# A change to a kernel

A Trainium2 kernel in raw Bass for eight cores. Each change is traced through the code before it is run; then its result is given, and at the end why.

## The inputs

From the reference program:

~~~python
kernel_name = 'mk_adj_resnorm_d2_adj_r2_3b35c4'
~~~

The reference program's inputs, by name, type and shape, before any split over the cores:

~~~text
x: float32 [8192, 128]
adj: float32 [8192, 8192]
L0_gnn_W: float32 [128, 128]
L1_gnn_W: float32 [128, 256]
L1_gnn_b: float32 [128]
~~~

## The kernel

This version passes the check below. Parts that the changes do not touch are left out, as marked.

~~~python
from contextlib import ExitStack
import numpy as np
import concourse.bass as bass
from concourse import mybir
F32 = mybir.dt.float32
I32 = mybir.dt.int32
U32 = mybir.dt.uint32
BF16 = mybir.dt.bfloat16
ALU = mybir.AluOpType
ACT = mybir.ActivationFunctionType
X_AXIS = mybir.AxisListType.X
P = 128
CORES = 8
N = 8192
D = 128
NT = N // P
OWN = N // CORES
OWN_TILES = OWN // P
NEEDED_TILES = 13
TILES = OWN_TILES + NEEDED_TILES
BANK = 512
EXT = 2
FEAT = D + EXT
ROW_FEAT = FEAT + 1
BITS = 16
FOLDED = N // BITS
MASK_PARTS = 2
# ... lines 28 to 35 left out
EDGE_TILES = 5
TILE_SLOTS = 3
UNUSED = 8 * 128
COLUMN_BIAS = 127 * FOLDED
TOP_BIT = -(1 << 23)
PAY = 5
LIST_PAY = 3
LIST_SLOTS = 3 * TOP
ROW_SLOTS = 3
PAIR = 2
UNITS = [(t, min(t + PAIR, TILES)) for t in range(0, TILES, PAIR)]
OWN_UNITS = OWN_TILES // PAIR
# ... lines 48 to 54 stand in the diff
LISTS = ((1, (OWN_TILES, OWN_TILES + 4)), (OWN_UNITS - 1, (OWN_TILES + 4, TILES)))
GROUP_ROOM = 8
# ... lines 57 to 66 stand in the diff
QUARTERS = 4
# ... lines 68 to 78 stand in the diff
DEN_EPS = 1e-10
CLIP = float(np.float32(1.0) - np.float32(EPS))
ATANH_CLIP = float(np.arctanh(np.float64(np.float32(CLIP))))
SERIES_BELOW = 0.25
# ... lines 83 to 85 left out
def build(nc, adj, adj_own, columns, own_columns, x, own_x, x_t, diag_in, w0, w1_t, bias, own_ids, out):
    with ExitStack() as ctx:
# ... lines 88 to 91 left out
        def sem(name):
            return ctx.enter_context(nc.semaphore(name))
        f0 = nc.dram_tensor("f0", (N, ROW_FEAT), F32, kind="Internal").ap()
        x1_all = nc.dram_tensor("x1_all", (N, D), F32, kind="Internal").ap()
# ... lines 96 to 101 stand in the diff
        x1_own = x_rows[:, 0:OWN_TILES]
        feats = shared[:, 0:NT * ROW_FEAT].rearrange("p (t f) -> p t f", f=ROW_FEAT)
        sums = sb("sums", [P, RING, ROW_FEAT])
        squares = sb("squares", [P, GROUP_ROOM, D])
        scratch = squares[:].rearrange("p t d -> p (t d)")
        words = sb("words", [P, TILES, FOUND])
        fixed = sb("fixed", [P, PAIR, FOUND], I32)
        span_base = sb("span_base", [P, PAIR, FOUND])
        group_1 = fixed[:].bitcast(F32)
        exponent = sb("exponent", [P, PAIR, FOUND], I32)
        top_bit = sb("top_bit", [P, PAIR, FOUND], I32)
        rest = sb("rest", [P, PAIR, FOUND])
# ... lines 114 to 146 left out
        diag = sb("diag", [P, NT])
# ... lines 148 to 167 left out
        before = sb("before", [P, P])
        fold_weights = sb("fold_weights", [P, BITS, P], BF16)
# ... lines 170 to 178 left out
        st0 = weighted[:].rearrange("p e r -> p (e r)")[:, 0:12 * NT].rearrange("p (c t) -> p c t", t=NT)
        scale = st0[:, 6]
        trouble = sb("trouble", [P, 5 + len(LISTS)])
        all_rest = scratch[:, 0:TILES * FOUND]
        all_top = onehots[:].rearrange("p s l -> p (s l)").bitcast(F32)[:, 0:TILES * FOUND]
# ... lines 184 to 189 left out
        no_weights = fold_weights[:, 0]
        p_fold = ps("p_fold", [P, 2 * BANK])
        p_h = ps("p_h", [P, OWN])
        p_pack = ps("p_pack", [P, BANK])
        p_late = ps("p_late", [P, 2 * BANK])
# ... lines 195 to 201 stand in the diff
        fold_weights_ready = sem("fold_weights_ready")
        weights_landed = sem("weights_landed")
        diag_landed = sem("diag_landed")
        linear_weights_landed = sem("linear_weights_landed")
        own_ids_landed = sem("own_ids_landed")
        x_cols_landed = [sem(f"x_cols_landed{q}") for q in range(QUARTERS)]
        mx_ready = sem("mx_ready")
        mx_copied = sem("mx_copied")
        x_squared = sem("x_squared")
        x_norms_added = sem("x_norms_added")
        mx_squared = sem("mx_squared")
        setup_norms_sq = sem("setup_norms_sq")
        setup_norms = sem("setup_norms")
        setup_ratio = sem("setup_ratio")
        setup_log = sem("setup_log")
        setup_angle = sem("setup_angle")
# ... lines 218 to 223 stand in the diff
        row_landed = [sem(f"row_landed{s}") for s in range(ROW_SLOTS)]
        mask_ready = sem("mask_ready")
        mask_folded = sem("mask_folded")
        words_found = sem("words_found")
        counts_ready = sem("counts_ready")
        prefix_ready = sem("prefix_ready")
# ... lines 230 to 252 left out
        dve_step = sem("dve_step")
# ... lines 254 to 301 left out
            def done(self, dve, instruction):
                self.n += 1
                instruction.then_inc(self.step, 1)
                dve.wait_ge(self.step, self.n)
        def wide(stat, width=D):
            return stat.unsqueeze(2).to_broadcast([P, stat.shape[1], width])
        def fused(result, a, scalar, b, op_a, op_b):
            return nc.vector.scalar_tensor_tensor(out=result, in0=a, scalar=scalar, in1=b, op0=op_a, op1=op_b)
        def artanh(dve, steps, c, ratio_out, ratio_sem):
            num, den = ratio_out
            steps.done(dve, nc.vector.tensor_scalar(den, c, -1.0, 1.0, ALU.mult, ALU.add))
            steps.done(dve, nc.vector.reciprocal(den, den))
            fused(num, c, 1.0, den, ALU.add, ALU.mult).then_inc(ratio_sem, 1)
        def artanh_series(dve, steps, c, t, result):
            steps.done(dve, nc.vector.tensor_tensor(t, c, c, ALU.mult))
            steps.done(dve, nc.vector.tensor_scalar(result, t, SERIES[0], None, ALU.mult))
            for coefficient in SERIES[1:]:
                steps.done(dve, fused(result, result, coefficient, t, ALU.add, ALU.mult))
            steps.done(dve, fused(result, result, 1.0, c, ALU.add, ALU.mult))
        def artanh_end(dve, steps, c, log, t2, result):
            steps.done(dve, fused(t2, log, -0.5, t2, ALU.mult, ALU.add))
            steps.done(dve, fused(t2, c, SERIES_BELOW, t2, ALU.is_lt, ALU.mult))
            steps.done(dve, fused(result, log, 0.5, t2, ALU.mult, ALU.add))
        def refine_root(dve, steps, square, root, t):
            steps.done(dve, nc.vector.reciprocal(t, root))
            steps.done(dve, fused(t, t, 0.5, square, ALU.mult, ALU.mult))
            steps.done(dve, fused(root, root, 0.5, t, ALU.mult, ALU.add))
        def moments(dve, steps, data, mean, var, var_sem):
# ... lines 330 to 340 left out
            nc.vector.tensor_scalar(var, var, 1.0 / D, EPS, ALU.mult, ALU.add).then_inc(var_sem, 1)
        def normalize(dve, steps, data, mean, var, std, t1, tile, factor=None):
# ... lines 343 to 346 left out
            for t in range(data.shape[1]):
                last = nc.vector.tensor_scalar(tile(t), data[:, t], mean[:, t:t + 1], t1[:, t:t + 1],
                                               ALU.subtract, ALU.mult)
            return last
        class Nodes:
            def __init__(self, sems, n, at, x):
                self.sems, self.n, self.tiles = sems, n, at.stop - at.start
# ... lines 354 to 361 left out
            def two_mean(self, dve, steps):
# ... lines 363 to 372 left out
                for k, (floor, op) in enumerate(((1.0, ALU.mult), (0.0, ALU.max))):
                    for t in range(self.tiles):
                        i = nc.vector.scalar_tensor_tensor(out=squares[:, t], in0=self.a[:, t], scalar=floor,
                                                           in1=self.a[:, t], op0=op, op1=ALU.mult,
                                                           accum_out=self.squared[:, k, t:t + 1])
# ... lines 378 to 383 left out
            def artanh_begin(self, dve, steps):
# ... lines 385 to 388 left out
                artanh(dve, steps, self.clipped, (self.log, self.s1), self.sems.ratio_ready)
# ... lines 390 to 404 left out
            def tanh_relu(self, act):
                act.wait_ge(self.sems.relu_norm, self.n)
                nc.scalar.activation(self.tanh, self.relu_norm, ACT.Tanh).then_inc(self.sems.relu_tanh, 1)
# ... lines 408 to 423 left out
        def half_tiles(h):
            return slice(h * OWN_TILES // HALVES, (h + 1) * OWN_TILES // HALVES)
        def store(engine, ready, h, stored):
            engine.wait_ge(ready, h + 1)
            tiles = half_tiles(h)
            engine.dma_start(out.rearrange("(t p) d -> p t d", p=P)[:, tiles], y_out[:, tiles]).then_inc(stored, 16)
# ... lines 430 to 432 left out
            k = t - OWN_TILES
            return (first_held[:, k] if k < FIRST_ROOM else last_held[:, k - FIRST_ROOM]), columns_landed[k], 16
        groups = [Nodes(sparse, n + 1, ring(a, b), x_rows[:, a:b]) for n, (a, b) in enumerate(GROUPS)]
# ... lines 436 to 441 stand in the diff
            return x_rows[:, t]
        def edge_tiles(u):
            a, b = UNITS[u]
            return EDGE_TILES if b - a == PAIR else TILE_SLOTS
        def gathers_of(u):
            a, b = UNITS[u]
# ... lines 448 to 455 left out
        def _(sp):
            sp.dma_start(ids[:, 0:OWN_TILES], own_ids).then_inc(own_ids_landed, 16)
            sp.dma_start(w0_sb[:], w0).then_inc(weights_landed, 16)
            sp.dma_start(diag[:], diag_in).then_inc(diag_landed, 16)
            for q in range(QUARTERS):
                part = slice(q * (N // QUARTERS), (q + 1) * (N // QUARTERS))
                sp.dma_start(x_cols[:, part], x_t[:, part]).then_inc(x_cols_landed[q], 16)
            def load_row(t):
                if t >= ROW_SLOTS:
                    sp.wait_ge(mask_ready, MASK_PARTS * (t - ROW_SLOTS + 1))
                sp.dma_start(rows[:, t % ROW_SLOTS], adj_own[t * P:(t + 1) * P])\
                    .then_inc(own_row_landed[t % ROW_SLOTS], 16)
            for t in range(EARLY_LOADS):
                load_row(t)
            sp.dma_start(x_rows[:, 0:OWN_TILES], own_x.rearrange("(t p) d -> p t d", p=P)).then_inc(own_x_landed, 16)
            sp.dma_start(w1_sb[:], w1_t.rearrange("(c p) o -> p c o", p=P)).then_inc(linear_weights_landed, 16)
            sp.dma_start(bias_sb[:], bias).then_inc(linear_weights_landed, 16)
# ... lines 473 to 479 stand in the diff
                load_row(t)
# ... lines 481 to 486 stand in the diff
            sp.wait_ge(y_stored, 16 * HALVES)
        @block.gpsimd
        def _(pool):
            def load_row(t):
                if t >= ROW_SLOTS:
                    pool.wait_ge(mask_ready, MASK_PARTS * (t - ROW_SLOTS + 1))
                gather(pool, rows[:, t % ROW_SLOTS], adj, ids[:, t:t + 1], row_landed[t % ROW_SLOTS])
# ... lines 494 to 518 left out
            def load_columns(t):
                to, landed, _ = columns_of(t)
                last = TILES - 1 - (TILES - 1 - (t >= OWN_TILES + FIRST_ROOM)) % ROW_SLOTS
                pool.wait_ge(mask_ready, MASK_PARTS * (last + 1))
# ... lines 523 to 527 left out
            for to, pattern, step in ((iota_all, [[1, PAIR * P]], 0), (lane, [[1, 1]], 1), (span_index, [[1, SPAN]], 0)):
                nc.gpsimd.iota(to[:], pattern=pattern, base=0, channel_multiplier=step,
                               allow_small_or_imprecise_dtypes=True).then_inc(consts_ready, 1)
            nc.gpsimd.iota(span_base[:], pattern=[[0, PAIR], [SPAN, SPANS], [0, TOP]], base=1, channel_multiplier=0,
                           allow_small_or_imprecise_dtypes=True).then_inc(consts_ready, 1)
            nc.gpsimd.iota(pos_base[:], pattern=[[ROOM, PAIR], [1, SLOTS]], base=UNUSED, channel_multiplier=0,
                           allow_small_or_imprecise_dtypes=True).then_inc(consts_ready, 1)
            nc.gpsimd.iota(row_base[:], pattern=[[0, len(UNITS)], [P, PAIR]], base=1, channel_multiplier=1,
                           allow_small_or_imprecise_dtypes=True).then_inc(consts_ready, 1)
            pool.wait_ge(ident_zeroed, 2)
            nc.gpsimd.affine_select(out=ident[:], in_=ident[:], compare_op=ALU.not_equal, fill=1.0, base=0,
# ... lines 539 to 544 stand in the diff
                    if part == 0:
                        pool.wait_ge(feats_stored, 16 * QUARTERS)
                    load_edges(part // 2, part % 2)
                    parts = part + 1
                for n, (_, (first, _)) in enumerate(LISTS):
# ... lines 550 to 552 left out
            for part in range(parts, 2 * len(UNITS) - 4):
                load_edges(part // 2, part % 2)
# ... lines 555 to 562 left out
            def general_nodes():
                pool.dma_start(feats, f0.rearrange("(t p) f -> p t f", p=P)).then_inc(g_feats_landed, 16)
# ... lines 565 to 568 left out
                with pool.Fori(0, NT):
# ... lines 570 to 575 left out
                    nc.gpsimd.tensor_tensor(all_ids[:], all_ids[:], step_ids[:], ALU.add).then_inc(g_ids_moved, 1)
# ... lines 577 to 587 left out
            def general_columns():
                nc.gpsimd.tensor_copy(all_ids[:], lane[:]).then_inc(g_ids_ready, 1)
                pool.wait_ge(g_ids_ready, 3)
                with pool.Fori(0, NT):
# ... lines 592 to 594 left out
                    nc.gpsimd.tensor_tensor(all_ids[:], all_ids[:], step_ids[:], ALU.add).then_inc(g_ids_moved, 1)
# ... lines 596 to 620 left out
        def _(pe):
            def features(c):
                if c % (CHUNKS // QUARTERS) == 0:
                    pe.wait_ge(x_cols_landed[c // (CHUNKS // QUARTERS)], 16)
                if c >= len(banks):
                    pe.wait_ge(mx_copied, c - len(banks) + 1)
                for t in range(CHUNK_TILES):
                    mm = pe.matmul(banks[c % len(banks)][:, t * D:(t + 1) * D],
                                   x_cols[:, c * BANK + t * P:c * BANK + (t + 1) * P], w0_sb[:],
                                   start=True, stop=True)
                mm.then_inc(mx_ready, 1)
            def x_norms(c):
                pe.wait_ge(x_squared, c + 1)
                for t in range(CHUNK_TILES):
                    at = c * CHUNK_TILES + t
                    mm = pe.matmul(p_norms[:, at:at + 1], x_sq[:, c % 2, t * P:(t + 1) * P], ones[:, 0:1],
                                   start=True, stop=True)
                mm.then_inc(x_norms_added, 1)
            def fold_part(t, part):
                folded = fold_banks[t % 2][:, 0:FOLDED]
                if part == 0:
                    if t > 1:
                        pe.wait_ge(words_found, t - 1)
                    pe.matmul(folded.rearrange("p (s i) -> p s i", i=SPAN), index_weight[:],
# ... lines 645 to 651 stand in the diff
                for part in range(MASK_PARTS):
                    fold_part(t, part)
            def prefix(u):
                a, b = UNITS[u]
                pe.wait_ge(counts_ready, u + 1)
                pe.matmul(p_pack[:, 0:b - a], before[:], count[:, a:b], start=True, stop=True).then_inc(prefix_ready, 1)
            def pack(u):
                a, b = UNITS[u]
                slots = SLOTS * (b - a)
                for s in range(slots):
                    if s % SLOTS == 0:
                        pe.wait_ge(onehots_ready, a + s // SLOTS + 1)
                    mm = pe.matmul(p_pack[:, PAIR:PAIR + EDGE_TILES * PAY], packed_onehot[:, s],
                                   payload[:, s].rearrange("p e c -> p (e c)"), start=s == 0, stop=s == slots - 1)
                mm.then_inc(edges_packed, 1)
            def add_flags(u):
                n = next(n for n, (last, _) in enumerate(LISTS) if u <= last)
                first = LISTS[n - 1][0] + 1 if n else 0
                pe.wait_ge(flags_onehots_ready, u + 1)
                for e in range(EDGE_TILES):
                    mm = pe.matmul(p_flags[:, n * NT:(n + 1) * NT], flag_lo[:, e], flag_hi[:, e],
                                   start=u == first and e == 0, stop=u == LISTS[n][0] and e == EDGE_TILES - 1)
                mm.then_inc(flags_added, 1)
# ... lines 675 to 678 left out
            def pack_list(n):
                a, b = LISTS[n][1]
                pe.wait_ge(list_onehots_ready, n + 1)
                for s in range(LIST_SLOTS):
                    mm = pe.matmul(p_list[:, 1:1 + LIST_PAY * (b - a)].rearrange("p (a b) -> p a b", a=LIST_PAY),
                                   onehots[:, s], list_pay[:, :, s, 0:b - a], start=s == 0, stop=s == LIST_SLOTS - 1)
                mm.then_inc(list_packed, 1)
            def add_edges(u):
# ... lines 687 to 690 left out
                for k in range(b - a):
                    for e in range(TILE_SLOTS):
                        mm = pe.matmul(p_sums[:, k * FEAT:(k + 1) * FEAT], weighted[:, k * TILE_SLOTS + e],
                                       edge_feat[:, u % EDGE_UNITS, 2 * k + e, 0:FEAT],
                                       start=e == 0, stop=e == TILE_SLOTS - 1)
                mm.then_inc(sums_ready, 1)
# ... lines 697 to 710 left out
            def turn_own(ready):
                pe.wait_ge(x1_ready, 1)
                for t in range(OWN_TILES):
                    mm = pe.transpose(p_late[:, t * P:(t + 1) * P], x1_own[:, t], ident[:])
                mm.then_inc(ready, 1)
# ... lines 716 to 723 left out
            def linear_sums(sems, h):
                pe.wait_ge(sems.h_copied, h + 1)
                for t in range(OWN_TILES)[half_tiles(h)]:
                    mm = pe.matmul(p_late[:, t * D:(t + 1) * D], h_t[:, t * P:(t + 1) * P], w1_sb[:, 1],
                                   start=False, stop=(t + 1) % (OWN_TILES // HALVES) == 0)
                mm.then_inc(sems.linear_ready, 1)
            pe.wait_ge(weights_landed, 16)
            pe.wait_ge(consts_ready, CONSTS)
            for c in range(CHUNKS):
                features(c)
                if c:
# ... lines 735 to 765 stand in the diff
            for v in SUMMED_LAST[:-1]:
                add_edges(v)
            pe.wait_ge(linear_weights_landed, 32)
# ... lines 769 to 773 left out
            for h in range(HALVES):
                for t in range(*GROUPS[-1]):
                    if h and t == GROUPS[-1][0] + BETWEEN:
                        linear_sums(sparse_linear, h - 1)
                    mm = add_half(t, h)
                mm.then_inc(sparse_linear.h_ready, 1)
# ... lines 780 to 783 left out
            def general_nodes():
                pe.wait_ge(g_feats_landed, 16)
                with pe.Fori(0, NT):
                    pe.wait_ge(g_row_landed, 16)
                    for c in range(CHUNKS):
                        for k in range(CHUNK_TILES):
                            at = (c * CHUNK_TILES + k) * P
                            mm = pe.transpose(fold_banks[c % 2][:, k * P:(k + 1) * P], rows[:, 0, at:at + P], ident[:])
                        mm.then_inc(g_turned, 1)
                        pe.wait_ge(g_turned_copied, c + 1)
                        for k in range(CHUNK_TILES):
                            mm = pe.matmul(p_sums[:, 0:FEAT], turned[:, c % 2, k * P:(k + 1) * P],
                                           feats[:, c * CHUNK_TILES + k, 0:FEAT], start=c == 0 and k == 0,
                                           stop=c == CHUNKS - 1 and k == CHUNK_TILES - 1)
                    mm.then_inc(g_sums_ready, 1)
# ... lines 799 to 829 left out
        def _(act):
            def mask_row(t, part):
                span = slice(part * N // MASK_PARTS, (part + 1) * N // MASK_PARTS)
                if part == 0:
                    if t < OWN_TILES:
# ... lines 835 to 843 stand in the diff
                    act.wait_ge(x_cols_landed[c // (CHUNKS // QUARTERS)], 16)
                if c >= 2:
                    act.wait_ge(x_norms_added, c - 1)
# ... lines 847 to 849 left out
                act.wait_ge(x_squared, c + 1)
                nc.scalar.activation(feats[:, c * CHUNK_TILES:(c + 1) * CHUNK_TILES, 0:D],
                                     banks[c % len(banks)].rearrange("p (t d) -> p t d", d=D), ACT.Copy)\
# ... lines 853 to 864 stand in the diff
            def scale_features(c):
                for t in range(c * CHUNK_TILES, (c + 1) * CHUNK_TILES):
                    i = nc.scalar.activation(feats[:, t, 0:D], feats[:, t, 0:D], ACT.Copy, scale=scale[:, t:t + 1])
                i.then_inc(act_scaled, 1)
            stages = [lambda g: g.root_norms(act), lambda g: g.log_ratio(act), lambda g: g.tanh_relu(act),
                      lambda g: g.root_var(act)]
            def stages_at(place):
                for n, first in enumerate(begin):
# ... lines 873 to 878 stand in the diff
                    scale_features(c)
            def copy_x1t(sems):
                act.wait_ge(sems.x1t_ready, 1)
                nc.scalar.activation(x1_t, p_late[:], ACT.Copy).then_inc(sems.x1t_copied, 1)
            for u in range((begin[-1] + STAGES - 1 + ACT_BEHIND) // PLACES + 1):
                for k in range(PAIR):
                    t = u * PAIR + k
                    for part in range(MASK_PARTS):
                        if EARLY_MASKS <= t < TILES:
                            mask_row(t, part)
                        if t == TILES - 1 and part == MASK_PARTS - 1:
                            act.wait_ge(mask_ready, MASK_PARTS * (t + 1))
                            copy_x1t(sparse_linear)
                        stages_at(PLACES * u + MASK_PARTS * k + part)
            def last_steps(sems):
                for h in range(HALVES):
                    act.wait_ge(sems.h_ready, h + 1)
                    part = slice(h * BANK, (h + 1) * BANK)
                    nc.scalar.activation(h_t[:, part], p_h[:, part], ACT.Copy).then_inc(sems.h_copied, 1)
# ... lines 898 to 908 left out
            def general_nodes():
                with act.Fori(0, NT):
# ... lines 911 to 914 left out
                    nc.scalar.activation(sums[:, 0, 0:FEAT], p_sums[:, 0:FEAT], ACT.Copy).then_inc(g_sums_copied, 1)
# ... lines 916 to 929 left out
        def _(dve):
# ... lines 931 to 938 left out
            v.tensor_copy(row_pay[:, :, 0], row_base[:, 0:TILES])
            v.tensor_scalar(row_key[:, 0:OWN_TILES], ids[:, 0:OWN_TILES], float(COLUMN_BIAS + 1), None, ALU.add)
# ... lines 941 to 944 left out
            done(v.tensor_tensor(from_own[:], iota[:, 0:NT], row_pay[:, 0:1, 1].to_broadcast([P, NT]), ALU.subtract))
            done(fused(others[:], from_own[:], float(OWN_TILES - 1), from_own[:], ALU.subtract, ALU.mult))
            done(v.tensor_scalar(others[:], others[:], 0.0, None, ALU.is_gt))
            def find(t):
                dve.wait_ge(mask_folded, MASK_PARTS * (t + 1))
# ... lines 950 to 1004 stand in the diff
                word = words[:, a:b]
                dve.wait_ge(words_found, b)
                done(v.tensor_scalar(fixed[:, 0:T], word, float(INDEX), None, ALU.mult))
                done(v.tensor_scalar(fixed[:, 0:T], fixed[:, 0:T], SPAN - 1, None, ALU.bitwise_and))
                v.tensor_tensor(group_1[:, 0:T], fixed[:, 0:T], span_base[:, 0:T], ALU.add)
                v.tensor_scalar(exponent[:, 0:T], word.bitcast(I32), 23, None, ALU.logical_shift_right)
                done(v.tensor_scalar(top_bit[:, 0:T], word.bitcast(I32), TOP_BIT, None, ALU.bitwise_and))
                done(v.tensor_tensor(rest[:, 0:T], word, top_bit[:, 0:T].bitcast(F32), ALU.subtract))
                fused(candidates[:, 0:T, 0:FOUND], exponent[:, 0:T], float(FOLDED), group_1[:, 0:T], ALU.mult, ALU.add)
                done(v.tensor_scalar(top_bit[:, 0:T], rest[:, 0:T].bitcast(I32), 23, None, ALU.logical_shift_right))
                done(fused(candidates[:, 0:T, FOUND:], top_bit[:, 0:T], float(FOLDED), group_1[:, 0:T],
                           ALU.mult, ALU.add))
                for k in range(T):
                    i = fused(candidates[:, k], candidates[:, k], row_key[:, a + k:a + k + 1], candidates[:, k],
                              ALU.not_equal, ALU.mult)
                done(i)
                for k in range(T):
                    i = v.max(best[:, a + k, 0:TOP], candidates[:, k])
                done(i)
                for k in range(T):
                    i = v.match_replace(candidates[:, k], best[:, a + k, 0:TOP], candidates[:, k], 0.0)
                done(i)
                for k in range(T):
                    i = v.max(best[:, a + k, TOP:], candidates[:, k])
                done(i)
                done(v.tensor_scalar(cols[:, 0:T], best[:, a:b, 0:SLOTS], float(COLUMN_BIAS), 0.0,
                                     ALU.subtract, ALU.max))
                done(v.tensor_scalar(used[:, 0:T], cols[:, 0:T], 1.0, None, ALU.min))
                v.tensor_reduce(count[:, a:b], used[:, 0:T], X_AXIS, ALU.add).then_inc(counts_ready, 1)
            def pack(u):
                a, b = UNITS[u]
                T = b - a
                S = T * SLOTS
                vals = packed_vals[:, 0:S].rearrange("p (t s) c -> p t s c", s=SLOTS)
                done(fused(pos[:, 0:T], used[:, 0:T], -float(UNUSED), pos_base[:, 0:T], ALU.mult, ALU.add))
                v.tensor_copy(vals[:, :, :, 2:PAY], row_pay[:, a:b].unsqueeze(2).to_broadcast([P, T, SLOTS, PAY - 2]))
                done(v.tensor_copy(vals[:, :, :, 0], cols[:, 0:T]))
                done(v.tensor_tensor(vals[:, :, :, 1], cols[:, 0:T], vals[:, :, :, 0], ALU.subtract))
                dve.wait_ge(prefix_ready, u + 1)
                first = p_pack[:, 0:T]
                v.tensor_tensor(ends[:, a:b], first, count[:, a:b], ALU.add)
                done(v.tensor_tensor(pos[:, 0:T], pos[:, 0:T], wide(first, SLOTS), ALU.add))
                for k in range(T):
                    i = fused(over[:, k], pos[:, k], float(ROOM * (k + 1)), pos[:, k], ALU.is_ge, ALU.mult)
                done(i)
                done(v.tensor_tensor(pos_i[:, 0:T], over[:, 0:T], pos[:, 0:T], ALU.add))
                positions = pos_i[:, 0:T].rearrange("p t s -> p (t s)")
                v.tensor_scalar(slot_i[:, 0:S], positions, 7, None, ALU.logical_shift_right)
                done(v.tensor_scalar(lane_i[:, 0:S], positions, P - 1, None, ALU.bitwise_and))
                done(v.tensor_tensor(slot_hot[:, 0:S], wide(slot_i[:, 0:S], EDGE_TILES),
                                     iota[:, 0:EDGE_TILES].unsqueeze(1).to_broadcast([P, S, EDGE_TILES]), ALU.is_equal))
                done(v.tensor_tensor(payload[:, 0:S], slot_hot[:, 0:S].unsqueeze(3).to_broadcast([P, S, EDGE_TILES, PAY]),
                                     packed_vals[:, 0:S].unsqueeze(2).to_broadcast([P, S, EDGE_TILES, PAY]), ALU.mult))
                for k in range(T):
                    some = slice(k * SLOTS, (k + 1) * SLOTS)
                    v.tensor_tensor(packed_onehot[:, some], wide(lane_i[:, some], P),
                                    iota[:].unsqueeze(1).to_broadcast([P, SLOTS, P]), ALU.is_equal)\
                        .then_inc(onehots_ready, 1)
            def point(u):
                dve.wait_ge(edges_packed, u + 1)
                done(v.tensor_copy(edges[:, u].rearrange("p e c -> p (e c)"), p_pack[:, PAIR:PAIR + EDGE_TILES * PAY]))
                fused(node_i[:], edges[:, u, :, 3], float(P), edges[:, u, :, 4], ALU.mult, ALU.add)
                done(v.tensor_tensor(col_1[:], edges[:, u, :, 0], edges[:, u, :, 1], ALU.add))
                v.tensor_scalar(edges[:, u, :, 2], edges[:, u, :, 2], 1.0, None, ALU.subtract)
                v.tensor_scalar(node_i[:], node_i[:], N.bit_length() - 1, None, ALU.logical_shift_left)
                done(v.tensor_scalar(col_i[:, u], col_1[:], -1.0, 0.0, ALU.add, ALU.max))
                v.tensor_tensor(flat_i[:, u], node_i[:], col_i[:, u], ALU.bitwise_or).then_inc(edges_ready, 1)
                if u < OWN_UNITS:
                    if u:
                        dve.wait_ge(flags_added, u)
                    v.tensor_scalar(flag_lo_i[:, 0:EDGE_TILES], col_i[:, u], P - 1, None, ALU.bitwise_and)
                    done(v.tensor_scalar(flag_hi_i[:, 0:EDGE_TILES], col_i[:, u], 7, None, ALU.logical_shift_right))
                    v.tensor_tensor(flag_hi, wide(flag_hi_i[:, 0:EDGE_TILES], NT),
                                    iota[:, 0:NT].unsqueeze(1).to_broadcast([P, EDGE_TILES, NT]), ALU.is_equal)
                    v.tensor_tensor(flag_lo, wide(flag_lo_i[:, 0:EDGE_TILES], P),
                                    iota[:].unsqueeze(1).to_broadcast([P, EDGE_TILES, P]), ALU.is_equal)\
                        .then_inc(flags_onehots_ready, 1)
# ... lines 1082 to 1100 left out
            def list_needed(n):
                a, b = LISTS[n][1]
                T = b - a
                dve.wait_ge(flags_added, LISTS[n][0] + 1)
# ... lines 1105 to 1108 left out
                v.scalar_tensor_tensor(out=needed, in0=flags, scalar=1.0, in1=others[:], op0=ALU.min,
                                       op1=ALU.mult, accum_out=needed_count[:, n:n + 1]).then_inc(needed_counted, 1)
# ... lines 1111 to 1136 left out
                if b < TILES:
                    done(v.tensor_scalar(listed_pos, listed_pos, -1.0, list_end[:], ALU.mult, ALU.add))
                    done(fused(left[:], listed_pos, float(T * P), needed, ALU.is_ge, ALU.mult))
# ... lines 1140 to 1142 left out
                tiles = slice(a - OWN_TILES, b - OWN_TILES)
                done(v.tensor_copy(list_out[:, :, tiles],
                                   p_list[:, 1:1 + LIST_PAY * T].rearrange("p (a b) -> p a b", a=LIST_PAY)))
                done(v.tensor_tensor(list_out[:, 1, tiles], list_out[:, 1, tiles], list_out[:, 0, tiles], ALU.subtract))
                v.tensor_copy(row_pay[:, a:b, 1], list_out[:, 1, tiles])
                v.tensor_copy(row_pay[:, a:b, 2], list_out[:, 2, tiles])
                i = fused(ids[:, a:b], list_out[:, 1, tiles], float(P), list_out[:, 2, tiles], ALU.mult, ALU.add)
# ... lines 1150 to 1155 stand in the diff
                i = groups[n].new_rows(dve, steps, lambda t: x1_tile(a + t), holds)
                i.then_inc(x1_ready, 1)
            def sums_there(n):
                dve.wait_ge(sums_added, (GROUPS[n][1] - 1) // PAIR + 1)
# ... lines 1160 to 1166 left out
            def stages_at(place):
                for n, first in enumerate(begin):
                    if 0 <= place - first < len(stages):
                        stages[place - first](n)
            def find_troubles():
# ... lines 1172 to 1179 left out
                a, b = LISTS[-1][1]
                v.tensor_scalar(trouble[:, 3:4], list_end[:], float((b - a) * P), None, ALU.is_gt)
                v.tensor_scalar(trouble[:, 5:], needed_count[:], float(LIST_SLOTS), None, ALU.is_gt)
                v.tensor_scalar(trouble[:, 1:2], trouble[:, 1:2], float(COLUMN_BIAS), None, ALU.is_gt)
                v.tensor_scalar(trouble[:, 2:3], trouble[:, 2:3], float(ROOM), None, ALU.is_gt)
                done(v.tensor_reduce(trouble[:, 4:5], all_rest, X_AXIS, ALU.max))
# ... lines 1186 to 1213 stand in the diff
                weight(w)
                finish_sums(w)
                if w == LAST_UNIT - 1:
                    stages_at(PLACES * len(UNITS))
# ... lines 1218 to 1220 left out
            def last_steps(sems):
                for h in range(HALVES):
                    tiles = half_tiles(h)
                    mean, var, std, t1 = (st[:, c, tiles] for c in (16, 17, 18, 19))
# ... lines 1225 to 1227 left out
                    moments(dve, steps, linear[:, tiles], mean, var, sems.var_ready)
# ... lines 1229 to 1233 left out
            v.tensor_scalar(overflow[:], p_pack[0:1, 0:1], 1.0, None, ALU.min).then_inc(overflow_ready, 1)
# ... lines 1235 to 1259 left out
def kernel(x, adj, L0_gnn_W, L1_gnn_W, L1_gnn_b):
# ... lines 1261 to 1263 left out
    shared = {
# ... lines 1265 to 1273 left out
    for core in range(CORES):
# ... lines 1275 to 1292 left out
~~~

## The check

Each version is built for the chip and then run in the instruction-level simulator with its race detector on. The run must end, and the outputs must be finite and agree with the reference within bounds. A version can fail by a data race, a semaphore race, a deadlock, NaN or inf, wrong values, a read of memory that it has not written, or a refusal by the build. The simulator fills memory that was never written with NaN and refuses most reads of bytes that still belong to an earlier tile.

## Change 1, to the kernel above

~~~diff
--- before.py
+++ after.py
@@ -48,7 +48,7 @@
 EDGE_UNITS = 4
 STAGES = 5
 PLACES = 4
-ACT_BEHIND = 3
+ACT_BEHIND = 6
 RING = 16
 FIRST_ROOM = 8
 GROUPS = ((0, 8), (8, 16), (16, 21))
@@ -57,10 +57,10 @@
 LAST_UNIT = len(UNITS) - 1
 OWN_COLUMNS_AFTER = [MASK_PARTS * (TILES - ROW_SLOTS) + k for k in (0, 0, 1, 2, 3, 4, 5, 6)]
 ROWS_AHEAD = 2
-PARTS_BEFORE_ROW = {12: 4, 13: 6, 14: 8, 15: 10, 16: 11, 17: 13, 18: 14, 19: 15, 20: 16}
-SUMMED_IN = {5: (0,), 6: (1, 2), 7: (3,), 8: (4, 5), 9: (6, 7)}
+PARTS_BEFORE_ROW = {11: 2, 12: 3, 13: 5, 14: 7, 15: 8, 16: 10, 17: 12, 19: 14}
+SUMMED_IN = {5: (0, 1), 6: (2, 3), 7: (4, 5), 8: (6,), 9: (7,)}
 SUMMED_LAST = (8, 9, 10)
-BEGIN = (4 * 8, 4 * 10)
+BEGIN = (4 * 7, 4 * 9)
 BETWEEN = 1
 HALVES = 2
 LIST_TILES = max(b - a for _, (a, b) in LISTS)
@@ -68,11 +68,14 @@
 CHUNK_TILES = BANK // D
 CHUNKS = NT // CHUNK_TILES
 SCALE_SHARES = 4
-EARLY_MASKS = 3
-EARLY_LOADS = 6
-FOLDED_AFTER = {9: 0, 10: 1}
-MASKED_AFTER = {8: (0, 0), 9: (0, 1), 12: (1, 0), 13: (1, 1)}
-FOUND_AFTER = 12
+POOL_SHARES = 2
+EARLY_MASKS = 4
+EARLY_LOADS = 7
+FOLDED_AFTER = {8: (0, 0), 9: (0, 1), 12: (1, 0), 13: (1, 1)}
+MASKED_AFTER = {7: (0, 0), 8: (0, 1), 11: (1, 0), 12: (1, 1)}
+FOUND_AFTER = {10: 0, 13: 1}
+DECODED_AFTER = 14
+TWO_MASKS_FROM = OWN_TILES + 1
 EPS = 1e-5
 MIN_NORM = 1e-15
 MIN_NORM_SQ = MIN_NORM * MIN_NORM
@@ -96,6 +99,7 @@
         rows = sb("rows", [P, ROW_SLOTS, N])
         mask = sb("mask", [P, N], BF16)
         shared = sb("shared", [P, max(OWN_TILES * OWN, NT * ROW_FEAT)])
+        late_mask = shared[:, N // 2:N].bitcast(BF16)
         own_held = shared[:, 0:OWN_TILES * OWN].rearrange("p (t r) -> p t r", r=OWN)
         first_held, last_held = (rows[:, slot].rearrange("p (t r) -> p t r", r=OWN) for slot in (0, 1))
         x_rows = sb("x_rows", [P, TILES, D])
@@ -195,7 +199,7 @@
         p_flags, p_list = p_late[:, 0:BANK], p_late[:, BANK:]
         p_sums = ps("p_sums", [P, BANK])
         banks = [p_flags, p_list, p_sums[:]]
-        p_norms = p_pack[:, 0:NT]
+        p_norms = p_pack[:, NT:2 * NT]
         fold_banks = [p_fold[:, 0:BANK], p_fold[:, BANK:]]
         ident_zeroed = sem("ident_zeroed")
         consts_ready = sem("consts_ready")
@@ -218,6 +222,7 @@
         setup_tanh = sem("setup_tanh")
         scale_ready = sem("scale_ready")
         act_scaled = sem("act_scaled")
+        pool_scaled = sem("pool_scaled")
         dve_scaled = sem("dve_scaled")
         feats_stored = sem("feats_stored")
         own_row_landed = [sem(f"own_row_landed{s}") for s in range(ROW_SLOTS)]
@@ -436,6 +441,10 @@
         general = Nodes(dense, 1, slice(0, 1), x_rows[:, OWN_TILES:OWN_TILES + 1])
         general_x = x_rows[:, OWN_TILES]
         begin = BEGIN
+        def mask_of(t):
+            return late_mask if t >= TWO_MASKS_FROM and (t - TWO_MASKS_FROM) % 2 == 0 else mask[:]
+        def last_masked_there(t):
+            return t - 1 if t < TWO_MASKS_FROM else t - 2
         def group_of(t):
             return next(n for n, (_, b) in enumerate(GROUPS) if t < b)
         def x1_tile(t):
@@ -473,7 +482,8 @@
             f0_view = f0.rearrange("(p t) f -> p t f", p=P)
             for q in range(QUARTERS):
                 tiles = slice(q * (NT // QUARTERS), (q + 1) * (NT // QUARTERS))
-                sp.wait_ge(dve_scaled, (q + 1) * (CHUNKS // QUARTERS) * (SCALE_SHARES - 1) // SCALE_SHARES)
+                sp.wait_ge(pool_scaled, (q + 1) * (CHUNKS // QUARTERS) * POOL_SHARES // SCALE_SHARES)
+                sp.wait_ge(dve_scaled, (q + 1) * (CHUNKS // QUARTERS) * (SCALE_SHARES - POOL_SHARES - 1) // SCALE_SHARES)
                 sp.wait_ge(act_scaled, (q + 1) * (CHUNKS // QUARTERS) // SCALE_SHARES)
                 sp.dma_start(f0_view[:, tiles], feats[:, tiles]).then_inc(feats_stored, 16)
             for t in range(EARLY_LOADS, OWN_TILES):
@@ -481,6 +491,8 @@
             sp.wait_ge(feats_stored, 16 * QUARTERS)
             for t in range(OWN_TILES):
                 sp.wait_ge(mask_ready, OWN_COLUMNS_AFTER[t])
+                if t >= OWN_TILES // 2:
+                    sp.wait_ge(mask_folded, MASK_PARTS * (TILES - 1))
                 sp.dma_start(own_held[:, t], own_columns[t * P:(t + 1) * P]).then_inc(own_columns_landed, 16)
             for h in range(HALVES):
                 store(sp, sparse_linear.y_ready, h, y_stored)
@@ -539,6 +551,12 @@
                                     pattern=[[-1, P]], channel_multiplier=1).then_inc(consts_ready, 1)
             nc.gpsimd.affine_select(out=before[:], in_=before[:], compare_op=ALU.is_ge, fill=0.0, base=-1,
                                     pattern=[[1, P]], channel_multiplier=-1).then_inc(consts_ready, 1)
+            pool.wait_ge(scale_ready, 1)
+            for c in range(CHUNKS):
+                if c % SCALE_SHARES < POOL_SHARES:
+                    tiles = slice(c * CHUNK_TILES, (c + 1) * CHUNK_TILES)
+                    nc.gpsimd.tensor_tensor(feats[:, tiles, 0:D], feats[:, tiles, 0:D], wide(scale[:, tiles]), ALU.mult)\
+                        .then_inc(pool_scaled, 1)
             parts = 0
             for t in range(OWN_TILES, TILES):
                 for part in range(parts, PARTS_BEFORE_ROW.get(t, parts)):
@@ -645,7 +663,7 @@
                               span_index[:].unsqueeze(1).to_broadcast([1, SPANS, SPAN]), start=True, stop=False)
                 pe.wait_ge(mask_ready, MASK_PARTS * t + part + 1)
                 for b in range(part * BITS // MASK_PARTS, (part + 1) * BITS // MASK_PARTS):
-                    mm = pe.matmul(folded, fold_weights[:, b], mask[:, b * FOLDED:(b + 1) * FOLDED],
+                    mm = pe.matmul(folded, fold_weights[:, b], mask_of(t)[:, b * FOLDED:(b + 1) * FOLDED],
                                    start=False, stop=b == BITS - 1)
                 mm.then_inc(mask_folded, 1)
             def fold(t):
@@ -735,31 +753,36 @@
                     x_norms(c - 1)
                 if c in FOLDED_AFTER:
                     pe.wait_ge(fold_weights_ready, 1)
-                    fold_part(0, FOLDED_AFTER[c])
+                    fold_part(*FOLDED_AFTER[c])
             x_norms(CHUNKS - 1)
-            for t in range(1, EARLY_MASKS):
-                fold(t)
             pe.wait_ge(mx_copied, CHUNKS)
-            pe.wait_ge(setup_norms_sq, 1)
-            for u in range(len(UNITS)):
+            prefix(0)
+            fold(2)
+            pack(0)
+            add_flags(0)
+            fold(3)
+            for u in range(1, len(UNITS)):
                 lists = [n for n, (last, _) in enumerate(LISTS) if u == last]
-                summed, next_summed = SUMMED_IN.get(u, ()), SUMMED_IN.get(u + 1, ())
+                summed = SUMMED_IN.get(u, ())
+                later = UNITS[u + 1] if u < LAST_UNIT else (0, 0)
+                if u < LAST_UNIT:
+                    fold(later[0])
                 prefix(u)
-                for v in summed[1:]:
+                for v in summed[:1]:
                     add_edges(v)
+                if later[1] - later[0] == PAIR:
+                    fold_part(later[0] + 1, 0)
                 pack(u)
                 if u < OWN_UNITS:
                     add_flags(u)
                 for n in lists:
                     list_prefix(n)
-                if 0 < u < LAST_UNIT:
-                    fold(UNITS[u + 1][0])
+                if later[1] - later[0] == PAIR:
+                    fold_part(later[0] + 1, 1)
                 for n in lists:
                     pack_list(n)
-                for v in next_summed[:1]:
+                for v in summed[1:]:
                     add_edges(v)
-                if u + 1 < len(UNITS) and UNITS[u + 1][0] + 1 < UNITS[u + 1][1]:
-                    fold(UNITS[u + 1][0] + 1)
                 if u == LAST_UNIT - 1:
                     pe.wait_ge(ids_ready, len(LISTS))
                     turn_own(sparse_linear.x1t_ready)
@@ -835,9 +858,11 @@
                         act.wait_ge(own_row_landed[t % ROW_SLOTS], 16 * (t // ROW_SLOTS + 1))
                     else:
                         act.wait_ge(row_landed[t % ROW_SLOTS], 16 * ((t - OWN_TILES) // ROW_SLOTS + 1))
-                if t:
-                    act.wait_ge(mask_folded, MASK_PARTS * (t - 1) + part + 1)
-                nc.scalar.activation(mask[:, span], rows[:, t % ROW_SLOTS, span].bitcast(U32), ACT.Sign)\
+                if t == TWO_MASKS_FROM:
+                    act.wait_ge(feats_stored, 16 * QUARTERS)
+                elif t:
+                    act.wait_ge(mask_folded, MASK_PARTS * last_masked_there(t) + part + 1)
+                nc.scalar.activation(mask_of(t)[:, span], rows[:, t % ROW_SLOTS, span].bitcast(U32), ACT.Sign)\
                     .then_inc(mask_ready, 1)
             for c in range(CHUNKS):
                 if c % (CHUNKS // QUARTERS) == 0:
@@ -853,12 +878,13 @@
                     .then_inc(mx_copied, 1)
                 if c in MASKED_AFTER:
                     mask_row(*MASKED_AFTER[c])
+            mask_row(2, 0)
             act.wait_ge(setup_norms_sq, 1)
             nc.scalar.activation(st0[:, 8:10], st0[:, 0:2], ACT.Sqrt).then_inc(setup_norms, 1)
-            mask_row(2, 0)
+            mask_row(2, 1)
             act.wait_ge(setup_ratio, 1)
             nc.scalar.activation(st0[:, 2], st0[:, 2], ACT.Ln).then_inc(setup_log, 1)
-            mask_row(2, 1)
+            mask_row(3, 0)
             act.wait_ge(setup_angle, 1)
             nc.scalar.activation(st0[:, 10], st0[:, 2], ACT.Tanh).then_inc(setup_tanh, 1)
             nc.scalar.activation(st0[:, 11], st0[:, 2], ACT.Exp, scale=-2.0).then_inc(setup_tanh, 1)
@@ -873,6 +899,7 @@
                     stage = place - ACT_BEHIND - first
                     if 0 <= stage < len(stages):
                         stages[stage](groups[n])
+            mask_row(3, 1)
             act.wait_ge(scale_ready, 1)
             for c in range(CHUNKS):
                 if c % SCALE_SHARES == SCALE_SHARES - 1:
@@ -950,55 +977,6 @@
                 for s in range(SPANS):
                     i = v.max(words[:, t, s * TOP:(s + 1) * TOP], fold_banks[t % 2][:, s * SPAN:(s + 1) * SPAN])
                 i.then_inc(words_found, 1)
-            ratio, clipped, t1, t2, g1 = (st0[:, c] for c in (2, 3, 4, 5, 7))
-            for c in range(CHUNKS):
-                dve.wait_ge(mx_copied, c + 1)
-                if c >= 2:
-                    dve.wait_ge(mx_squared, c - 1)
-                for t in range(c * CHUNK_TILES, (c + 1) * CHUNK_TILES):
-                    i = v.scalar_tensor_tensor(out=squares[:, t % GROUP_ROOM], in0=feats[:, t, 0:D], scalar=1.0,
-                                               in1=feats[:, t, 0:D], op0=ALU.mult, op1=ALU.mult,
-                                               accum_out=st0[:, 1, t:t + 1])
-                i.then_inc(mx_squared, 1)
-                if c == FOUND_AFTER:
-                    find(0)
-            x_norm, mx_norm, tanh, q = (st0[:, c] for c in range(8, 12))
-            dve.wait_ge(mx_squared, CHUNKS)
-            dve.wait_ge(x_norms_added, CHUNKS)
-            done(v.tensor_copy(st0[:, 0], p_norms))
-            v.tensor_scalar(st0[:, 0:2], st0[:, 0:2], MIN_NORM_SQ, None, ALU.max).then_inc(setup_norms_sq, 1)
-            dve.wait_ge(setup_norms_sq, 1)
-            dve.wait_ge(setup_norms, 1)
-            refine_root(dve, steps, st0[:, 0:2], st0[:, 8:10], st0[:, 2:4])
-            done(v.tensor_scalar(clipped, x_norm, CLIP, None, ALU.min))
-            artanh(dve, steps, clipped, (ratio, t1), setup_ratio)
-            artanh_series(dve, steps, clipped, st0[:, 10], t2)
-            done(v.reciprocal(g1, x_norm))
-            done(v.tensor_tensor(g1, g1, mx_norm, ALU.mult))
-            dve.wait_ge(setup_log, 1)
-            artanh_end(dve, steps, clipped, ratio, t2, ratio)
-            v.tensor_tensor(ratio, ratio, g1, ALU.mult).then_inc(setup_angle, 1)
-            done(v.reciprocal(scale, mx_norm))
-            dve.wait_ge(diag_landed, 16)
-            v.tensor_copy(feats[:, :, FEAT], diag[:])
-            done(v.memset(feats[:, :, D + 1], 1.0))
-            dve.wait_ge(setup_tanh, 2)
-            done(v.tensor_tensor(scale, scale, tanh, ALU.mult))
-            done(v.tensor_scalar(t1, q, 1.0, None, ALU.add))
-            done(v.reciprocal(t1, t1))
-            done(fused(q, q, 4.0, t1, ALU.mult, ALU.mult))
-            done(v.tensor_tensor(q, q, t1, ALU.mult))
-            gamma = t2
-            done(v.tensor_scalar(q, q, EPS, None, ALU.max))
-            done(v.reciprocal(gamma, q))
-            done(v.tensor_scalar(feats[:, :, D], gamma, 2.0, -1.0, ALU.mult, ALU.add))
-            fused(scale, gamma, 2.0, scale, ALU.mult, ALU.mult).then_inc(scale_ready, 1)
-            dve.wait_ge(scale_ready, 1)
-            for c in range(CHUNKS):
-                if c % SCALE_SHARES != SCALE_SHARES - 1:
-                    tiles = slice(c * CHUNK_TILES, (c + 1) * CHUNK_TILES)
-                    v.tensor_tensor(feats[:, tiles, 0:D], feats[:, tiles, 0:D], wide(scale[:, tiles]), ALU.mult)\
-                        .then_inc(dve_scaled, 1)
             def decode(u):
                 a, b = UNITS[u]
                 T = b - a
@@ -1150,6 +1128,61 @@
                 i.then_inc(ids_ready, 1)
                 dve.wait_ge(ids_ready, n + 1)
                 v.tensor_scalar(row_key[:, a:b], ids[:, a:b], float(COLUMN_BIAS + 1), None, ALU.add)
+            ratio, clipped, t1, t2, g1 = (st0[:, c] for c in (2, 3, 4, 5, 7))
+            for c in range(CHUNKS):
+                dve.wait_ge(mx_copied, c + 1)
+                if c >= 2:
+                    dve.wait_ge(mx_squared, c - 1)
+                for t in range(c * CHUNK_TILES, (c + 1) * CHUNK_TILES):
+                    i = v.scalar_tensor_tensor(out=squares[:, t % GROUP_ROOM], in0=feats[:, t, 0:D], scalar=1.0,
+                                               in1=feats[:, t, 0:D], op0=ALU.mult, op1=ALU.mult,
+                                               accum_out=st0[:, 1, t:t + 1])
+                i.then_inc(mx_squared, 1)
+                if c in FOUND_AFTER:
+                    find(FOUND_AFTER[c])
+                if c == DECODED_AFTER:
+                    decode(0)
+            x_norm, mx_norm, tanh, q = (st0[:, c] for c in range(8, 12))
+            dve.wait_ge(mx_squared, CHUNKS)
+            dve.wait_ge(x_norms_added, CHUNKS)
+            done(v.tensor_copy(st0[:, 0], p_norms))
+            v.tensor_scalar(st0[:, 0:2], st0[:, 0:2], MIN_NORM_SQ, None, ALU.max).then_inc(setup_norms_sq, 1)
+            dve.wait_ge(setup_norms_sq, 1)
+            pack(0)
+            dve.wait_ge(setup_norms, 1)
+            refine_root(dve, steps, st0[:, 0:2], st0[:, 8:10], st0[:, 2:4])
+            done(v.tensor_scalar(clipped, x_norm, CLIP, None, ALU.min))
+            artanh(dve, steps, clipped, (ratio, t1), setup_ratio)
+            artanh_series(dve, steps, clipped, st0[:, 10], t2)
+            done(v.reciprocal(g1, x_norm))
+            done(v.tensor_tensor(g1, g1, mx_norm, ALU.mult))
+            point(0)
+            find(2)
+            dve.wait_ge(setup_log, 1)
+            artanh_end(dve, steps, clipped, ratio, t2, ratio)
+            v.tensor_tensor(ratio, ratio, g1, ALU.mult).then_inc(setup_angle, 1)
+            done(v.reciprocal(scale, mx_norm))
+            dve.wait_ge(diag_landed, 16)
+            v.tensor_copy(feats[:, :, FEAT], diag[:])
+            done(v.memset(feats[:, :, D + 1], 1.0))
+            find(3)
+            dve.wait_ge(setup_tanh, 2)
+            done(v.tensor_tensor(scale, scale, tanh, ALU.mult))
+            done(v.tensor_scalar(t1, q, 1.0, None, ALU.add))
+            done(v.reciprocal(t1, t1))
+            done(fused(q, q, 4.0, t1, ALU.mult, ALU.mult))
+            done(v.tensor_tensor(q, q, t1, ALU.mult))
+            gamma = t2
+            done(v.tensor_scalar(q, q, EPS, None, ALU.max))
+            done(v.reciprocal(gamma, q))
+            done(v.tensor_scalar(feats[:, :, D], gamma, 2.0, -1.0, ALU.mult, ALU.add))
+            fused(scale, gamma, 2.0, scale, ALU.mult, ALU.mult).then_inc(scale_ready, 1)
+            dve.wait_ge(scale_ready, 1)
+            for c in range(CHUNKS):
+                if POOL_SHARES <= c % SCALE_SHARES < SCALE_SHARES - 1:
+                    tiles = slice(c * CHUNK_TILES, (c + 1) * CHUNK_TILES)
+                    v.tensor_tensor(feats[:, tiles, 0:D], feats[:, tiles, 0:D], wide(scale[:, tiles]), ALU.mult)\
+                        .then_inc(dve_scaled, 1)
             def new_rows(n):
                 a, b = GROUPS[n]
                 holds = list_out[:, 0, a - OWN_TILES:b - OWN_TILES] if a >= OWN_TILES else None
@@ -1186,28 +1219,31 @@
                 v.tensor_scalar(trouble[:, 0:1], trouble[:, 0:1], 1.0, None, ALU.is_ge)
                 done(v.tensor_scalar(trouble[:, 4:5], trouble[:, 4:5], 1.0, None, ALU.is_ge))
                 v.tensor_reduce(troubles[:], trouble[:], X_AXIS, ALU.max).then_inc(troubles_ready, 1)
-            for u in range(len(UNITS)):
+            decode(1)
+            for u in range(1, len(UNITS)):
                 summed = SUMMED_IN.get(u, ())
-                if u:
-                    find(UNITS[u][0])
+                later = UNITS[u + 1] if u < LAST_UNIT else (0, 0)
+                if u > 1:
+                    decode(u)
                 for w in summed[:1]:
                     weight(w)
-                stages_at(PLACES * u)
-                for t in range(UNITS[u][0] + 1, UNITS[u][1]):
-                    find(t)
-                decode(u)
+                if u < LAST_UNIT:
+                    find(later[0])
+                pack(u)
                 for w in summed[:1]:
                     finish_sums(w)
+                stages_at(PLACES * u)
+                point(u)
+                for n, (last, _) in enumerate(LISTS):
+                    if u == last:
+                        list_needed(n)
                 for w in summed[1:]:
                     weight(w)
                 stages_at(PLACES * u + 1)
-                pack(u)
-                point(u)
+                if later[1] - later[0] == PAIR:
+                    find(later[0] + 1)
                 for w in summed[1:]:
                     finish_sums(w)
-                for n, (last, _) in enumerate(LISTS):
-                    if u == last:
-                        list_needed(n)
                 stages_at(PLACES * u + 2)
                 stages_at(PLACES * u + 3)
             for w in SUMMED_LAST:
~~~

### Trace

1. The hunks in order.
 - Constants: `ACT_BEHIND` 6, new tables for edge parts, sums, `BEGIN`, early masks and loads, folds and finds; `POOL_SHARES` 2, `TWO_MASKS_FROM` 9.
 - `late_mask` is the upper part of `shared`.
 - `p_norms` moves to `p_pack[:, NT:2 * NT]`.
 - New semaphore `pool_scaled`; new `mask_of` and `last_masked_there`.
 - SP: store waits, and a `mask_folded` wait before late own columns.
 - Pool: scales half the feature chunks.
 - PE: folds read `mask_of(t)`; fold parts come from a table; `pe.wait_ge(setup_norms_sq, 1)` goes; unit 0 is peeled; the unit loop is reordered.
 - ACT: mask waits and placement.
 - DVE: setup moves below the helpers, with `decode(0)`, `pack(0)`, `point(0)`, `find(1)`, `find(2)` and `find(3)` inside; the loop is reordered.

2. `late_mask`. `shared` has max(8192, 64*131) = 8384 floats. Floats 4096:8192 viewed as bf16 give 8192 elements, one full mask. It overlaps `feats` and `own_held` tiles 4 to 7. Tiles 9, 11, ..., 19 use it. At t=9 ACT waits `feats_stored` 64, so all reads of `feats` for the stores are over, and the scalings precede those stores. Tile 10 waits for tile 8's folds, tile 11 for tile 9's. Own columns 4 to 7 wait `mask_folded` 40, which is tiles 0 to 19 folded. Own columns 0 to 3 end at float 4096. Closed.

3. Scaling counts. Quarter q has chunks 4q to 4q+3: Pool takes two, DVE one (remainder 2), ACT one. The waits are 2(q+1), q+1 and q+1, which match. Pool's `tensor_tensor` has only SBUF operands and runs after `scale_ready`, which follows DVE's wait on `mx_copied` 16. `scale` lies in `weighted`. The body of `weight` is left out; its first call is at u=5, and the gathers it needs follow `feats_stored` on Pool. No fault shown.

4. Setup progress. ACT masks (0,0) after c=7, and PE folds it after features(8). (1,0) is masked after c=11, needs `mask_folded` 1, and is folded after features(12). `find(0)` after DVE's c=10 needs 2 folds, `find(1)` after c=13 needs 4. `decode(0)` after c=14 needs `words_found` 2. All are available without a cycle.

5. After the chunks, PE runs `prefix(0)`, `fold(2)`, `pack(0)`, `add_flags(0)`, `fold(3)`. `fold(2)` needs mask (2,1), which ACT issues after Sqrt, released by `setup_norms_sq`. DVE raises that before `pack(0)`. `point(0)` waits for PE's pack. `find(2)` precedes `setup_angle`, and mask (3,0) needs only `mask_folded` 5. Mask (3,1) comes after Tanh and Exp, and `find(3)` precedes the `setup_tanh` wait. No cycle. SP's row 6 waits `mask_ready` 8, reached before `scale_ready`, and `diag` is already requested. Closed.

6. Unit loop, u=1: DVE `decode(1)`, `find(4)`, `pack(1)`, `point(1)`, list 0, `find(5)`. PE: `fold(4)`, `prefix(1)`, part (5,0), `pack(1)`, flags, `list_prefix`, part (5,1), `pack_list`. Part (5,0) needs `words_found` 4, from finds 0 to 3. Closed. At u=3, part (9,1) precedes `pack_list(1)`. Row 9 uses list 0, and ACT's wait there is on stores already fed. Closed.

7. u=5: DVE `weight(0)` precedes `find(12)`; PE runs `fold(12)`, `prefix(5)`, `add_edges(0)`. The second sum goes after part (13,1), and DVE finishes it after `find(13)`. Pool reaches unit 4's edges before row 16, and slot 0 of the four is freed at u=5. Unit 5 goes before row 17, unit 6 before row 19, and units 7 and 8 after row 20. Unit 7 is needed at u=9; row 20 needs only `mask_ready` 36. No cycle.

8. ACT lag. DVE place 28 is served at ACT place 34, after mask (17,0), which needs tile 15's part 0 folded. Place 31 needs ACT place 36, after mask (18,0), which needs tile 16's part 0, folded before PE's `prefix(7)`. Group 1 begins at 36 and is served at 42, after `copy_x1t`. `turn_own` ends PE's u=9, whose inputs `weight(7)` and `pack(9)` precede DVE's place 36. Last group: units 8 to 10 follow in `SUMMED_LAST`. Closed.

9. `p_norms`. `p_pack` is `[P, BANK]` in fp32, 2 KiB, exactly one bank. Norms occupy columns 64:128, `prefix(0)` writes 0:2, and `pack(0)` writes 2:27. Do the start flags destroy the norms? The Trainium skill's PSUM page says `first_mm` clears bits, not data, so columns 64:128 survive. That value concern closes.

10. Is PE's `prefix(0)` ordered with DVE's read of the norms? DVE runs `decode(0)`, whose last instruction increments `counts_ready` to 1, then the c=15 squares, then waits `x_norms_added` 16 and runs `done(v.tensor_copy(st0[:, 0], p_norms))`. PE runs `x_norms(CHUNKS - 1)`, `pe.wait_ge(mx_copied, CHUNKS)`, then `prefix(0)`: `pe.wait_ge(counts_ready, u + 1)` and a matmul into `p_pack[:, 0:2]`. `mx_copied` comes from ACT and is not raised by the norm read. `counts_ready` 1 is raised before that read. The removed wait was the one satisfied only after it.

11. Could another edge order them? DVE's read waits `x_norms_added` 16, raised by the PE matmul before `prefix(0)`, so it does not put the read after the prefix. `prefix_ready` is first awaited by DVE inside `pack(0)`, after the read. PE waits nothing else between. Nothing orders the TensorE write with the VectorE read, on the same bank and all partitions. The PSUM page counts that as a collision even at different columns and asks for guarding by bank and quadrant; moving to columns 64:128 of one bank does not separate them.

12. Other PSUM reads. `pack(0)` on PE waits `onehots_ready`, raised after the norm read and the read of `first`. `prefix(1)` needs `decode(1)`, which follows `point(0)`. `add_flags(0)` enters `banks[0]` after `mx_copied` 16. `fold(2)` waits `words_found` 1. These are ordered.

13. SBUF aliases for `packed_onehot`, `payload`, `flag_lo` and `x_sq` are in left-out lines, so whether unit 0's early work meets setup data cannot be judged.

14. Weighing: counts, slots and progress close. The one fault found is the unordered pair `prefix(0)` write and `p_norms` read in the single bank of `p_pack`, left open by the deleted `setup_norms_sq` wait. Values would survive because the bytes are disjoint, so the forecast is a bank conflict reported as a data race; the remaining doubt is whether the detector judges by bank or by byte.

Verdict before the run: it fails with a data race (chance of passing: 32 in 100).

### Result

The version failed with a data race.

~~~text
PsumBankConflict: PSUM bank conflict (core 0): DVE READ(p_pack) and the earlier PE WRITE(p_pack) both use PSUM bank 4, partitions 0-31, and nothing orders them: the earlier instruction is PE instruction #163 and engine DVE is only synchronized with PE instructions through #162.
Prior Instruction I-1021 :  PE Matmult wait:S[counts_ready]>=1 out=[dt.float32@p_pack_set:[[512, 128], [1, 2]]] in=[dt.float32@count_set:[[21, 128], [1, 2]], dt.float32@before_set:[[128, 128], [1, 128]]] start_tensor_calc=True stop_tensor_calc=True tile_size=(128, 128) tile_position=(0, 0)  update:S[prefix_ready]++1
Current Instruction I-2655 : DVE TensorCopy wait:S[x_norms_added]>=16 out=[dt.float32@weighted_set:[[1024, 128], [1, 64]]] in=[dt.float32@p_pack_set+64:[[512, 128], [1, 64]]]  update:S[dve_step]++1
~~~

## Trying a fix

Steps 10 and 11 found this: PE #163 is `prefix(0)`, released by `counts_ready` 1; DVE's `p_norms` copy in bank 4 knows PE only through #162. The repair must hold `prefix(0)` until the norms are read, which the deleted `setup_norms_sq` wait supplied.

~~~diff
--- before.py
+++ after.py
@@ -757,4 +757,5 @@
             x_norms(CHUNKS - 1)
             pe.wait_ge(mx_copied, CHUNKS)
+            pe.wait_ge(setup_norms_sq, 1)
             prefix(0)
             fold(2)
~~~

DVE raises `setup_norms_sq` only after `done` has waited for the norm copy, so the prefix write now follows the read. DVE needs `x_norms_added` 16, `mx_copied` 16 and finds 0 and 1 before it, all fed by PE work ahead of the new wait, so no cycle forms. Later writes of `p_pack` follow DVE's reads. The remaining risk is a second fault in left-out aliases used by unit 0's early work, or in the reordered unit loop. Chance of passing: 77 in 100.

The patched version passed the check.

The pass confirms that the restored wait orders `prefix(0)` after the norm copy; the patched version was not run on a chip. It cures the fault and keeps the change's reordering. It gives up the overlap of `prefix(0)`, and of the first part of `fold(2)` behind it, with DVE's last squares, norm copy and clamp; the second part needs mask (2,1), which ACT issues only after its own `setup_norms_sq` wait. "must hold" is too strong: norms in a separate bank would do. Running `decode(0)` after the copy would also order the pair.

## Why change 1 failed

The deciding rule is that of the Trainium skill's PSUM page: two engines must not use one bank and quadrant at the same time, disjoint columns included. Before the change, the `setup_norms_sq` wait stood ahead of every `prefix`, and DVE raises that semaphore only after the norm copy has completed.

A chip could be harmed: where the accesses overlap in time, the page gives `PSUM_COLLISION`, status 1004 and mostly wrong data for the reader. That overlap was not run.

The trace in hindsight. The forecast was right, by the right cause. Step 10 decided it, with step 11 ruling out other edges and step 9 the bank size. The result settles step 14's doubt whether "the detector judges by bank or by byte": it judges by bank.

Step 14 also says "Values would survive because the bytes are disjoint"; the PSUM page says colliding readers mostly get wrong data even at disjoint columns.

Steps 3 and 13 rested on left-out lines for `weight` and the aliases, and said so; the patched version shows no such fault in the simulator.

To carry over. When a change moves a matmul earlier or deletes a wait before it, list every read or write by another engine in the same PSUM bank and quadrant and find the semaphore that orders each pair; disjoint columns do not separate them.
